# A change to a kernel

A Trainium2 kernel in raw Bass. Each change is traced through the code before it is run; then its result is given, and at the end why.

## The inputs

From the reference program:

~~~python
kernel_name = 'mk_decoder_postln_d1_seqx_r8_4ce92a'
~~~

The reference program's inputs, by name, type and shape:

~~~text
x: float32 [16, 64, 256]
ctx_512: float32 [16, 64, 64]
L0_attn_slope_rate: float32 [16, 1, 1]
L0_attn_w_qkv: float32 [256, 6144]
L0_attn_w_gate: float32 [256, 2048]
L0_attn_w_out: float32 [2048, 256]
L0_attn_rms_weight: float32 [2048]
L0_xattn_Wc: float32 [256, 256]
L0_xattn_bc: float32 [256]
L0_ffn_Wg: float32 [8, 256]
L0_ffn_w1: float32 [8, 704, 256]
L0_ffn_w3: float32 [8, 704, 256]
L0_ffn_w2: float32 [8, 256, 704]
~~~

## The kernel

This version passes the check below. Parts that the changes do not touch are left out, as marked.

~~~python
from contextlib import ExitStack
import concourse.bass as bass
import concourse.mybir as mybir
from concourse.alu_op_type import AluOpType as ALU
ACT = mybir.ActivationFunctionType
F32 = mybir.dt.float32
F32R = mybir.dt.float32r
I32 = mybir.dt.int32
U32 = mybir.dt.uint32
AX_X = mybir.AxisListType.X
P = 128
BATCHES, SEQ, HID = 16, 64, 256
T = BATCHES * SEQ
KT = HID // P
TT = T // P
H, D = 16, 128
HALF = 512
TH = HALF // P
PAIRS = H // 2
STEPS = 2 * H
GROUPS, HD = 4, 16
XH = GROUPS * 4
CTX = GROUPS * HD
ROWS = 32
NR = P // ROWS
E, INTER = 8, 704
ITILES = -(-INTER // P)
HB = INTER // 2
ITAIL = INTER - (ITILES - 1) * P
SLOTS = 4
MIN_TILES = 2 * T // P
MAX_TILES = MIN_TILES + E - 1
EPS_RMS = 1e-6
EPS_LN = 1e-5
def decoder_layer(nc, d):
    with ExitStack() as ctx:
        def sb(name, shape, dt=F32):
            return ctx.enter_context(nc.sbuf_tensor(name, shape, dt))
        def psum(name):
            return ctx.enter_context(nc.psum_tensor(name, [P, 512], F32))
        def sem(name):
            return ctx.enter_context(nc.semaphore(name))
        acc = sb("acc", [P, TT, HID])
        rms_w = sb("rms_w", [P, H])
        slope = sb("slope", [P, H])
        ident = sb("ident", [P, P])
        ones = sb("ones", [P, P])
        before = sb("before", [P, P])
        mhalf = sb("mhalf", [P, TT])
        eps_ln = sb("eps_ln", [P, 1])
        x_rows = sb("x_rows", [P, TT, HID])
        x2 = sb("x2", [P, TT, HID])
        k_all = sb("k_all", [P, BATCHES, 2, P])
        v_all = sb("v_all", [P, BATCHES, GROUPS, 2 * HD])
        wc = sb("wc", [P, KT, HID])
        wg = sb("wg", [P, KT, E])
        bc = sb("bc", [P, HID])
        st1 = sb("st1", [P, TT, 6])
        mv1 = sb("mv1", [P, TT, 2])
        rs1 = sb("rs1", [P, TT])
        z2 = [sb(f"z2_{i}", [P, HID]) for i in range(2)]
        st2 = sb("st2", [P, TT, 6])
        mv2 = sb("mv2", [P, TT, 2])
        rs2 = sb("rs2", [P, TT])
        x1T = [sb(f"x1T_{i}", [P, KT, P]) for i in range(2)]
        prob = [sb(f"prob{i}", [P, XH, SEQ]) for i in range(2)]
        pmax = sb("pmax", [P, XH])
        prob_sum = [sb(f"prob_sum{i}", [P, XH]) for i in range(2)]
        prec = [sb(f"prec{i}", [P, XH]) for i in range(2)]
        probT = [sb(f"probT{i}", [P, 4, P]) for i in range(2)]
        xo = sb("xo", [P, HID])
        xoT = sb("xoT", [P, KT, P])
        x2T = sb("x2T", [P, KT, P])
        ms = sb("ms", [P, TT])
        zero = sb("zero", [P, HID])
        numbers = sb("numbers", [P, MAX_TILES + 1])
        base = sb("base", [P, E])
        logit = sb("logit", [P, TT, E])
        best = sb("best", [P, TT, E])
        best_at = sb("best_at", [P, TT, E], U32)
        chosen = sb("chosen", [P, TT, 2])
        pick = sb("pick", [P, TT, 2, E])
        both = sb("both", [P, TT, E])
        sofar = sb("sofar", [P, TT + 1, E])
        pos = sb("pos", [P, TT, E])
        pos_of = sb("pos_of", [P, TT, 2, E])
        slot_of = sb("slot_of", [P, TT, 2], U32)
        slot = [sb(f"slot{i}", [P, TT], U32) for i in range(2)]
        lower = sb("lower", [P, TT])
        upper = sb("upper", [P, TT])
        ratio = sb("ratio", [P, TT])
        w_best = [sb(f"w_best{i}", [P, TT]) for i in range(2)]
        w_part = sb("w_part", [P, 4, TT])
        weight = [sb(f"weight{i}", [P, TT]) for i in range(2)]
        counts = sb("counts", [P, E])
        more = sb("more", [P, E, TT])
        tiles_of = sb("tiles_of", [P, E])
        run = [sb(f"run{i}", [P, E]) for i in range(2)]
        past = sb("past", [P, MAX_TILES + 1, E - 1])
        skip = sb("skip", [P, E - 1])
        skips = sb("skips", [P, MAX_TILES + 1, E - 1])
        row_f = sb("row_f", [P, MAX_TILES + 1])
        expert = sb("expert", [P, MAX_TILES + 1])
        wrap = sb("wrap", [P, MAX_TILES + 1])
        halves_of = sb("halves_of", [P, 2, MIN_TILES])
        pairs_f = sb("pairs_f", [P, 2])
        row = sb("row", [P, MAX_TILES + 1], I32)
        place = sb("place", [P, MAX_TILES + 1], I32)
        need = sb("need", [P, MAX_TILES + 1], I32)
        free_at = sb("free_at", [P, E], I32)
        seen = sb("seen", [P, 3])
        last_odd = sb("last_odd", [P, 1], I32)
        stores_lo = sb("stores_lo", [P, 2], I32)
        stores_all = sb("stores_all", [P, 2], I32)
        x_sorted = nc.dram_tensor("x_sorted", (E * T, HID), F32, kind="Internal").ap()
        y_sorted = nc.dram_tensor("y_sorted", (E * T, HID), F32, kind="Internal").ap()
        rms_r = sb("rms_r", [P, TT])
        region = ExitStack()
        def early(name, shape, dt=F32):
            return region.enter_context(nc.sbuf_tensor(name, shape, dt))
        ctx_rows = early("ctx_rows", [P, BATCHES, CTX])
        x_raw = early("x_raw", [P, KT, T])
        xh = early("xh", [P, KT, T], F32R)
        xl = early("xl", [P, KT, T], F32R)
        wa_raw = [early(f"w{a}_raw", [P, KT, 3, D]) for a in range(2)]
        wv_raw = early("wv_raw", [P, KT, 2, D])
        wo_raw = early("wo_raw", [P, 2, HID])
        wa_h = [early(f"w{a}_h", [P, KT, 3, D], F32R) for a in range(2)]
        wa_l = [early(f"w{a}_l", [P, KT, 3, D], F32R) for a in range(2)]
        wv_h = early("wv_h", [P, KT, 2 * D], F32R)
        wv_l = early("wv_l", [P, KT, 2 * D], F32R)
        wo_s = early("wo_s", [P, 2, HID])
        dist = early("dist", [P, P])
        visible = early("visible", [P, P])
        decay = early("decay", [P, H, P])
        qT = [early(f"qT{i}", [P, HALF]) for i in range(2)]
        kT = [early(f"kT{i}", [P, HALF]) for i in range(2)]
        tg = [early(f"tg{i}", [P, HALF]) for i in range(2)]
        pT = [early(f"pT{i}", [P, HALF]) for i in range(2)]
        v_sb = [early(f"v{c}", [P, TH, 2, D]) for c in range(2)]
        go = [early(f"go{a}", [P, T]) for a in range(2)]
        o_sq = [early(f"o_sq{i}", [P, HALF]) for i in range(2)]
        sq_acc = early("sq_acc", [P, T])
        region.close()
# ... lines 145 to 156 left out
        sc_all = ctx.enter_context(nc.psum_tensor("ps_qkgv", [P, NR, 512], F32))
# ... lines 158 to 195 left out
        s_x1t, s_x1T = sem("x1_turned"), sem("x1T_ready")
        s_sc, s_mx, s_sub, s_pe = sem("cross_scores"), sem("row_max"), sem("max_off"), sem("exp_done")
        s_pr = sem("sum_inverse")
        s_pt, s_pT = [sem(f"prob_turned{i}") for i in range(2)], [sem(f"probT_ready{i}") for i in range(2)]
        s_pvx, s_xo = sem("cross_values"), sem("xo_ready")
# ... lines 201 to 225 left out
        CROSS_STEPS = range(-4, TT + 2)
        def has(p):
            return 0 <= p < TT
        def expert_steps(eng, last, stage):
            stage(-1, 1, False, True, False)
            stage(0, 0, True, True, False)
            stage(1, 1, True, True, True)
            stage(2, 0, True, True, True)
            with eng.Fori(3, last, 2) as i:
                stage(i, 1, True, True, True)
                stage(i + 1, 0, True, True, True)
            stage(last, 1, True, True, True)
            stage(last + 1, 0, True, False, True)
            stage(last + 2, 1, False, False, True)
        def later(i, n):
            return i >= n if isinstance(i, int) else n <= 3
        def one(t, i):
            return t[0:1, i:i + 1] if isinstance(i, int) else t[0:1, bass.ds(i, 1)]
        @block.sync
        def _(sp):
# ... lines 246 to 279 left out
            sp.wait_ge(s_zt, 1)
            for rows in (x_sorted, y_sorted):
                sp.dma_start(rows.rearrange("(p t) n -> p t n", p=P),
                             zero[:, None, :].to_broadcast([P, E * TT, HID])).then_inc(s_xz, 16)
            def load_expert(e):
                for dst, src in ((w13[:, e % SLOTS, :, :], d["w13"][e]),
                                 (w2[:, e % SLOTS, 0:ITILES - 1, :], d["w2a"][e]),
                                 (w2[0:ITAIL, e % SLOTS, ITILES - 1, :], d["w2b"][e])):
                    sp.dma_start(dst, src).then_inc(s_we, 16)
                sp.wait_ge(s_we, 48 * (e + 1))
# ... lines 290 to 295 left out
                sp.wait_ge(s_yd, ready)
                load_expert(e)
            for half in range(2):
                ts = slice(half * TT // 2, (half + 1) * TT // 2)
                sp.wait_ge(s_x3, (half + 1) * TT // 2)
                sp.dma_start(d["out"].rearrange("(t p) n -> p t n", p=P)[:, ts, :], acc[:, ts, :]).then_inc(s_out, 16)
            sp.wait_ge(s_out, 32)
        @block.scalar
        def _(act):
            act.wait_ge(s_arg, 1)
            nc.scalar.activation(decay[:, :, :], decay[:, :, :], ACT.Exp).then_inc(s_exp, 1)
            def values(n_v, c, part, wait_free, it):
                act.wait_ge(s_pv, n_v + 1)
                if wait_free:
                    act.wait_ge(s_o, 4 * it - 1 + c)
                nc.scalar.activation(v_sb[c][:, 2 * part:2 * part + 2, :, :],
                                     ps_v[:, :].rearrange("p (j a e) -> p j a e", j=2, a=2),
                                     ACT.Silu).then_inc(s_v, 1)
            def step(it, s, first):
                n = 4 * it + s
                par = s % 2
                act.wait_ge(s_pq, n + 1)
                if not (first and s < 2):
                    act.wait_ge(s_s, n - 1)
                nc.scalar.activation(qT[par][:, :], ps_q[:, :], ACT.Silu).then_inc(s_q, 1)
                if s < 2:
                    values(4 * it + 2 * s, s, 0, not first, it)
                act.wait_ge(s_pk, n + 1)
                nc.scalar.activation(kT[par][:, :], ps_k[:, :], ACT.Silu).then_inc(s_k, 1)
                if s < 2:
                    values(4 * it + 2 * s + 1, s, 1, False, it)
                if not (first and s == 0):
                    act.wait_ge(s_go, n)
                    if not (first and s < 3):
                        act.wait_ge(s_sqa, n - 2)
                    nc.scalar.activation(o_sq[1 - par][:, :], ps_o[:, :], ACT.Square).then_inc(s_sq, 1)
                act.wait_ge(s_pg, n + 1)
                nc.scalar.activation(tg[par][:, :], ps_g[:, :], ACT.Tanh, scale=0.5).then_inc(s_g, 1)
            for s in range(4):
                step(0, s, True)
            with act.Fori(1, PAIRS) as it:
                for s in range(4):
                    step(it, s, False)
            act.wait_ge(s_go, STEPS)
            act.wait_ge(s_sqa, STEPS - 2)
            nc.scalar.activation(o_sq[(STEPS - 1) % 2][:, :], ps_o[:, :], ACT.Square).then_inc(s_sq, 1)
            def exponentials(q, heads):
                if heads[0] == 0:
                    act.wait_ge(s_sub, 2 * q + 2)
                    if q >= 2:
                        act.wait_ge(s_pr, q - 1)
                for h in heads:
                    ins = nc.scalar.activation(prob[q % 2][:, h, :], prob[q % 2][:, h, :], ACT.Exp,
                                               accum_out=prob_sum[q % 2][:, h:h + 1])
                if heads[-1] == XH - 1:
                    ins.then_inc(s_pe, 1)
            for p in CROSS_STEPS:
                if has(p + 3):
                    act.wait_ge(s_x1t, p + 4)
                    if p + 2 >= 1:
                        act.wait_ge(s_sc, p + 2)
                    nc.scalar.activation(x1T[(p + 3) % 2][:, :, :].rearrange("p k t -> p (k t)"),
                                         ps_o[:, 0:HID], ACT.Copy, scale=HD ** -0.5).then_inc(s_x1T, 1)
                if has(p - 1):
                    act.wait_ge(s_x2t, p)
                    if p >= 2:
                        act.wait_ge(s_rt, p - 1)
                    nc.scalar.activation(x2T[:, :, :].rearrange("p k t -> p (k t)"),
                                         ps_s[:, 0:HID], ACT.Copy).then_inc(s_x2T, 1)
                if has(p):
                    act.wait_ge(s_xot, p + 1)
                    if p >= 1:
                        act.wait_ge(s_wcd, p)
                    nc.scalar.activation(xoT[:, :, :].rearrange("p k t -> p (k t)"),
                                         ps_x[:, 0:HID], ACT.Copy).then_inc(s_xoT, 1)
                for b, heads in enumerate((range(0, 8), range(8, 12), range(12, XH))):
                    if has(p + 2):
                        exponentials(p + 2, heads)
                    if has(p + 1) and b < 2:
                        act.wait_ge(s_pt[b], p + 2)
                        if p >= 0:
                            act.wait_ge(s_pvx, p + 1)
                        nc.scalar.activation(probT[b][:, :, :].rearrange("p j t -> p (j t)"),
                                             ps_pt[b][:, :], ACT.Copy).then_inc(s_pT[b], 1)
            act.wait_ge(s_dif, 1)
            nc.scalar.activation(ratio[:, :], ratio[:, :], ACT.Exp).then_inc(s_rexp, 1)
            act.wait_ge(s_row, 1)
            last = act.value_load(last_odd[0:1, 0:1], min_val=MIN_TILES - 4, max_val=MAX_TILES - 5) + 3
            act.wait_ge(s_scat, 2 * TT * 16)
            def load_tile(r, par):
                act.dma_start(xt_rows[par][:, :], x_sorted[bass.ds(r, P), :]).then_inc(s_xt[par], 16)
            def row_at(i):
                return act.value_load(one(row, i), min_val=0, max_val=E * T - P)
            for i in range(2):
                load_tile(row_at(i), i)
            def expert_stage(i, par, h, t, y):
                nxt = 1 - par
                if h and t:
                    r = row_at(i + 2)
                if y:
                    r_y = row_at(i - 1)
                if h and t:
                    act.wait_ge(s_tt, i + 1)
                    load_tile(r, par)
                if h:
                    for c in range(2):
                        act.wait_ge(s_h[c], i + 1)
                        if later(i, 1):
                            act.wait_ge(s_hm[c], i)
                        nc.scalar.activation(act_h[:, c * HB:(c + 1) * HB], sc_all[:, 2 * c, 0:HB], ACT.Silu
                                             ).then_inc(s_si[c], 1)
                if t:
                    act.wait_ge(s_tt, i + 2)
                    if later(i, 1):
                        act.wait_ge(s_h[1], i)
                    nc.scalar.activation(xtT[nxt][:, :, :].rearrange("p k t -> p (k t)"), ps_x1[:, 0:HID], ACT.Copy
                                         ).then_inc(s_tT, 1)
                if y:
                    act.wait_ge(s_yr, i)
                    act.dma_start(y_sorted[bass.ds(r_y, P), :], y_rows[nxt][:, :]).then_inc(s_yst[nxt], 16)
                if h:
                    act.wait_ge(s_ht, i + 1)
                    if later(i, 1):
                        act.wait_ge(s_yd, i)
                    nc.scalar.activation(hidT[par][:, 0:4, :].rearrange("p k t -> p (k t)"), ps_s[:, :], ACT.Copy
                                         ).then_inc(s_hT[0], 1)
            expert_steps(act, last, expert_stage)
        @block.gpsimd
        def _(pool):
            nc.gpsimd.iota(dist[:, :], pattern=[[1, P]], base=0, channel_multiplier=-1,
                           allow_small_or_imprecise_dtypes=True).then_inc(s_dist, 1)
            nc.gpsimd.memset(visible[:, :], 1.0).then_inc(s_vis, 1)
            pool.wait_ge(s_vis, 1)
            nc.gpsimd.affine_select(out=visible[:, :], in_=visible[:, :], compare_op=ALU.is_ge, fill=0.0,
                                    base=0, pattern=[[1, P]], channel_multiplier=-1).then_inc(s_vis, 1)
            pool.wait_ge(s_vis, 2)
            nc.gpsimd.memset(visible[0:SEQ, SEQ:P], 0.0).then_inc(s_vis, 1)
            pool.wait_ge(s_dist, 1)
            pool.wait_ge(s_vis, 3)
            nc.gpsimd.tensor_tensor(dist[:, :], dist[:, :], visible[:, :], ALU.mult).then_inc(s_dist, 1)
            nc.gpsimd.memset(sq_acc[:, :], 0.0).then_inc(s_zero, 1)
            nc.gpsimd.memset(acc[:, :, :], 0.0).then_inc(s_zero, 1)
            pool.wait_ge(s_zero, 1)
            def add_squares(n, s):
                c = s % 2
                half = sq_acc[:, c * HALF:(c + 1) * HALF]
                pool.wait_ge(s_sq, n + 1)
                if not isinstance(n, int) or n >= 2:
                    pool.wait_ge(s_sqa, n - 1)
                nc.gpsimd.tensor_tensor(half, half, o_sq[s % 2][:, :], ALU.add).then_inc(s_sqa, 1)
            for s in range(4):
                add_squares(s, s)
            nc.gpsimd.memset(k_all[:, :, :, :], 0.0).then_inc(s_kz, 1)
            nc.gpsimd.memset(v_all[:, :, :, :], 0.0).then_inc(s_vz, 1)
            nc.gpsimd.memset(zero[:, :], 0.0).then_inc(s_zt, 1)
            nc.gpsimd.iota(numbers[:, :], pattern=[[1, MAX_TILES + 1]], base=0, channel_multiplier=0,
                           allow_small_or_imprecise_dtypes=True).then_inc(s_rc, 1)
            nc.gpsimd.iota(base[:, :], pattern=[[T, E]], base=0, channel_multiplier=0,
                           allow_small_or_imprecise_dtypes=True).then_inc(s_rc, 1)
            nc.gpsimd.memset(sofar[:, 0, :], 0.0).then_inc(s_rc, 1)
# ... lines 456 to 469 left out
            for hh in range(2):
                rows = slice(hh * SEQ, (hh + 1) * SEQ)
                pool.wait_ge(s_va, 1) if hh else pool.wait_ge(s_sqa, STEPS)
                nc.gpsimd.tensor_copy(v_all[rows, :, :, hh * HD:(hh + 1) * HD],
                                      ctx_rows[rows, :, :].rearrange("p b (g d) -> p b g d", g=GROUPS)
                                      ).then_inc(s_va, 1)
            def inv_root(out, var, eps_ready, done, count, eps):
                if eps is not None:
                    nc.gpsimd.tensor_tensor(var, var, eps, ALU.add).then_inc(eps_ready, 1)
                    pool.wait_ge(eps_ready, count)
                nc.gpsimd.tensor_tensor(out, var, mhalf[:, 0:out.shape[1]], ALU.pow).then_inc(done, 1)
            pool.wait_ge(s_const, 4)
            pool.wait_ge(s_ms, 1)
            pool.wait_ge(s_va, 2)
            inv_root(rms_r[:, :], ms[:, :], None, s_rms, 1, None)
            pool.wait_ge(s_wl, 48)
            for p in CROSS_STEPS:
                if has(p + 4):
                    q = p + 4
                    pool.wait_ge(s_m1, q + 1)
                    inv_root(rs1[:, q:q + 1], mv1[:, q, 1:2], s_e1, s_r1, q + 1, eps_ln[:, :])
                    pool.wait_ge(s_x1, q + 1)
                    nc.gpsimd.tensor_tensor(acc[:, q, :], x_rows[:, q, :], bc[:, :], ALU.add).then_inc(s_x1b, 1)
                if has(p - 2):
                    q = p - 2
                    pool.wait_ge(s_pos, q + 1)
                    nc.gpsimd.tensor_tensor(pos_of[:, q, :, :], pick[:, q, :, :],
                                            pos[:, q, None, :].to_broadcast([P, 2, E]), ALU.mult
                                            ).then_inc(s_po2, 1)
                    for n, half in enumerate((4, 2, 1)):
                        pool.wait_ge(s_po2, 4 * q + n + 1)
                        nc.gpsimd.tensor_tensor(pos_of[:, q, :, 0:half], pos_of[:, q, :, 0:half],
# ... lines 502 to 507 left out
                    for k in range(2):
                        pool.indirect_dma_start(
                            out=x_sorted, out_offset=bass.IndirectOffsetOnAxis(ap=slot_of[:, q, k:k + 1], axis=0),
                            in_=x2[:, q, :], in_offset=None).then_inc(s_scat, 16)
                if has(p):
                    pool.wait_ge(s_m2, p + 1)
                    inv_root(rs2[:, p:p + 1], mv2[:, p, 1:2], s_e2, s_r2, p + 1, eps_ln[:, :])
            def gather(k, t):
                pool.indirect_dma_start(out=y_got[k][:, t, :], out_offset=None, in_=y_sorted,
                                        in_offset=bass.IndirectOffsetOnAxis(ap=slot[k][:, t:t + 1], axis=0)
                                        ).then_inc(s_ga[k][t], 16)
            def stored(counts, nth):
                n = [pool.value_load(counts[0:1, par:par + 1], min_val=0, max_val=16 * MAX_TILES)
                     for par in range(2)]
                for par in range(2):
                    pool.wait_ge(s_yst[par], n[par])
                nc.gpsimd.tensor_tensor(seen[:, nth - 1:nth], ones[:, 0:1], ones[:, 0:1], ALU.add).then_inc(s_seen, 1)
                pool.wait_ge(s_seen, nth)
# ... lines 526 to 539 left out
        def _(dve):
# ... lines 541 to 545 left out
            def split_a(i, a, base):
                dve.wait_ge(s_wa[a], 16 * i + 16)
                nc.vector.tensor_copy(wa_h[a][:, :, :, :], wa_raw[a][:, :, :, :]).then_inc(s_hi, 1)
                dve.wait_ge(s_hi, base)
                nc.vector.tensor_tensor(wa_l[a][:, :, :, :], wa_raw[a][:, :, :, :], wa_h[a][:, :, :, :],
                                        ALU.subtract).then_inc(s_wasp[a], 1)
            def split_v(i, base):
                raw = wv_raw[:, :, :, :].rearrange("p k a e -> p k (a e)")
                dve.wait_ge(s_wv, 16 * i + 16)
                nc.vector.tensor_copy(wv_h[:, :, :], raw).then_inc(s_hi, 1)
                dve.wait_ge(s_hi, base)
                nc.vector.tensor_tensor(wv_l[:, :, :], raw, wv_h[:, :, :], ALU.subtract).then_inc(s_wvsp, 1)
# ... lines 558 to 560 left out
            dve.wait_ge(s_dist, 2)
            nc.vector.tensor_scalar(slope[:, :], slope[:, :], -1.0, None, ALU.mult).then_inc(s_arg_pre, 1)
            dve.wait_ge(s_arg_pre, 1)
            nc.vector.tensor_tensor(decay[:, :, :], dist[:, None, :].to_broadcast([P, H, P]),
                                    slope[:, :, None].to_broadcast([P, H, P]), ALU.mult).then_inc(s_arg, 1)
            dve.wait_ge(s_exp, 1)
            nc.vector.tensor_tensor(decay[:, :, :], decay[:, :, :],
                                    visible[:, None, :].to_broadcast([P, H, P]), ALU.mult).then_inc(s_decay, 1)
            def mask(m, s, it_of, early):
                dve.wait_ge(s_s, m + 1)
                if not early:
                    dve.wait_ge(s_o, m - 1)
                a = s // 2
                head = decay[:, bass.ds(2 * it_of + a, 1), :] if not isinstance(it_of, int) \
                    else decay[:, 2 * it_of + a:2 * it_of + a + 1, :]
                nc.vector.tensor_tensor(pT[s % 2][:, :].rearrange("p (j i) -> p j i", j=TH),
                                        ps_s[:, :].rearrange("p (j i) -> p j i", j=TH),
                                        head.to_broadcast([P, TH, P]), ALU.mult).then_inc(s_p, 1)
            def gate(m, s):
                a, c = s // 2, s % 2
                dve.wait_ge(s_o, m + 1)
                dve.wait_ge(s_g, m + 1)
                nc.vector.scalar_tensor_tensor(out=go[a][:, c * HALF:(c + 1) * HALF], in0=tg[s % 2][:, :],
                                               scalar=1.0, in1=ps_o[:, :], op0=ALU.add, op1=ALU.mult
                                               ).then_inc(s_go, 1)
            def add_out(i, c):
                for b in range(2):
                    dve.wait_ge(s_y[b], 2 * i + c + 1)
                    part = acc[:, TH * c + 2 * b:TH * c + 2 * b + 2, :].rearrange("p t n -> p (t n)")
                    nc.vector.tensor_tensor(part, part, ps_y[b][:, :], ALU.add).then_inc(s_ya[b], 1)
            def step(it, s, first):
                n = 4 * it + s
                last_it = it - 1 if s == 0 else it
                if not (first and s == 0):
                    mask(n - 1, (s - 1) % 4, last_it, first and s < 3)
                if s == 0:
                    if not first:
                        dve.wait_ge(s_pg, n)
                    split_a(it, 1, 3 * it + 4)
                if not (first and s == 0):
                    if not first and s in (1, 2):
                        dve.wait_ge(s_y[1], 2 * it - 1 + s - 1)
                    gate(n - 1, (s - 1) % 4)
                if s < 2 and not first:
                    add_out(it - 1, s)
            def scale_out(it):
                dve.wait_ge(s_wo, 16 * it + 16)
                for a in range(2):
                    r = rms_w[:, 2 * it + a:2 * it + a + 1] if isinstance(it, int) \
                        else rms_w[:, bass.ds(2 * it + a, 1)]
                    ins = nc.vector.tensor_scalar(wo_s[:, a, :], wo_raw[:, a, :], r, 0.5, ALU.mult, ALU.mult)
                ins.then_inc(s_wosc, 1)
            def pair(it, first, last):
                for s in range(4):
                    step(it, s, first)
                    if s == 0 and first:
                        dve.wait_ge(s_zero, 2)
                    if s == 2:
                        if not last:
                            dve.wait_ge(s_pg, 4 * it + 2)
                            split_a(it + 1, 0, 3 * it + 5)
                        scale_out(it)
                    if s == 3 and not last:
                        dve.wait_ge(s_pv, 4 * it + 4)
                        split_v(it + 1, 3 * it + 6)
            pair(0, True, False)
            with dve.Fori(1, PAIRS - 1) as it:
                pair(it, False, False)
            pair(PAIRS - 1, False, True)
            mask(STEPS - 1, 3, PAIRS - 1, False)
            add_out(PAIRS - 1, 0)
            gate(STEPS - 1, 3)
            add_out(PAIRS - 1, 1)
            dve.wait_ge(s_pms, 1)
            nc.vector.tensor_scalar(ms[:, :], ps_x[:, 0:TT], 1.0 / (H * D), EPS_RMS, ALU.mult, ALU.add
                                    ).then_inc(s_ms, 1)
            dve.wait_ge(s_xr, 16)
            dve.wait_ge(s_va, 2)
            dve.wait_ge(s_kl, 16 * 16)
            dve.wait_ge(s_rms, 1)
            for b in range(2):
                dve.wait_ge(s_ya[b], 2 * PAIRS)
            tt, tred = nc.vector.tensor_tensor, nc.vector.tensor_reduce
            for p in CROSS_STEPS:
                if has(p + 4):
                    q = p + 4
                    nc.vector.scalar_tensor_tensor(out=acc[:, q, :], in0=acc[:, q, :], scalar=rms_r[:, q:q + 1],
                                                   in1=x_rows[:, q, :], op0=ALU.mult, op1=ALU.add).then_inc(s_z1, 1)
                    dve.wait_ge(s_z1, q + 1)
                    nc.vector.bn_stats(st1[:, q, :], acc[:, q, :]).then_inc(s_b1, 1)
                    dve.wait_ge(s_b1, q + 1)
                    nc.vector.bn_aggr(mv1[:, q, :], st1[:, q, :]).then_inc(s_m1, 1)
                if has(p - 1):
                    q = p - 1
                    dve.wait_ge(s_r2, q + 1)
                    nc.vector.tensor_scalar(x2[:, q, :], z2[q % 2][:, :], mv2[:, q, 0:1], rs2[:, q:q + 1],
                                            ALU.subtract, ALU.mult).then_inc(s_x2, 1)
                if has(p + 1):
                    q = p + 1
                    dve.wait_ge(s_pe, q + 1)
                    nc.vector.reciprocal(prec[q % 2][:, :], prob_sum[q % 2][:, :]).then_inc(s_pr, 1)
                if has(p + 4):
                    q = p + 4
                    dve.wait_ge(s_r1, q + 1)
                    nc.vector.tensor_scalar(x_rows[:, q, :], acc[:, q, :], mv1[:, q, 0:1], rs1[:, q:q + 1],
                                            ALU.subtract, ALU.mult).then_inc(s_x1, 1)
                if has(p):
                    dve.wait_ge(s_pvx, p + 1)
                    dve.wait_ge(s_pr, p + 1)
                    if p >= 1:
                        dve.wait_ge(s_xot, p)
                    for b in range(2):
                        rows = slice(b * SEQ, (b + 1) * SEQ)
                        src = ps_x[:, :].rearrange("p (j b h d) -> p j b h d", b=2, h=2, d=HD)[rows, :, b, :, :]
                        tt(xo[rows, :].rearrange("p (j h d) -> p j h d", h=2, d=HD), src,
                           prec[p % 2][rows, :].rearrange("p (j h) -> p j h", h=2)[:, :, :, None]
                           .to_broadcast([SEQ, XH // 2, 2, HD]), ALU.mult).then_inc(s_xo, 1)
                if has(p - 2):
                    q = p - 2
                    dve.wait_ge(s_cnt, q + 1)
                    tt(pos[:, q, :], ps_x1[:, E:2 * E], base[:, :], ALU.add).then_inc(s_pos, 1)
                if has(p + 2):
                    q = p + 2
                    dve.wait_ge(s_sc, q + 1)
                    tred(pmax[:, :].rearrange("p (r c) -> p r c", r=NR),
                         sc_all[:, :, 0:2 * P].rearrange("p r (c t) -> p r c t", t=SEQ), AX_X, ALU.max
                         ).then_inc(s_mx, 1)
                    dve.wait_ge(s_mx, q + 1)
                    if q >= 2:
                        dve.wait_ge(s_pt[1], q - 1)
                    for f in range(2):
                        tt(prob[q % 2][:, 8 * f:8 * f + 8, :].rearrange("p (r h) t -> p r h t", r=NR),
                           sc_all[:, :, f * P:(f + 1) * P].rearrange("p r (h t) -> p r h t", h=2),
                           pmax[:, :].rearrange("p (r f h) -> p r f h", r=NR, f=2)[:, :, f, :, None]
                           .to_broadcast([P, NR, 2, SEQ]), ALU.subtract).then_inc(s_sub, 1)
                if has(p - 1):
                    q = p - 1
                    dve.wait_ge(s_rt, q + 1)
                    nc.vector.tensor_copy(logit[:, q, :], ps_x1[:, 0:E]).then_inc(s_lg, 1)
                    dve.wait_ge(s_lg, q + 1)
                    nc.vector.max(best[:, q, :], logit[:, q, :]).then_inc(s_sort, 1)
                    dve.wait_ge(s_sort, q + 1)
                    nc.vector.max_index(best_at[:, q, :], best[:, q, :], logit[:, q, :]).then_inc(s_at, 1)
                    dve.wait_ge(s_at, q + 1)
                    nc.vector.tensor_copy(chosen[:, q, :], best_at[:, q, 0:2]).then_inc(s_ch, 1)
                    dve.wait_ge(s_ch, q + 1)
                    tt(pick[:, q, :, :], numbers[:, None, 0:E].to_broadcast([P, 2, E]),
                       chosen[:, q, :, None].to_broadcast([P, 2, E]), ALU.is_equal).then_inc(s_pk2, 1)
                    dve.wait_ge(s_pk2, q + 1)
                    tt(both[:, q, :], pick[:, q, 0, :], pick[:, q, 1, :], ALU.add).then_inc(s_both, 1)
                    dve.wait_ge(s_both, 2 * q + 1)
                    tt(sofar[:, q + 1, :], sofar[:, q, :], both[:, q, :], ALU.add).then_inc(s_both, 1)
                if has(p):
                    dve.wait_ge(s_wcd, p + 1)
                    dve.wait_ge(s_x1b, p + 1)
                    tt(z2[p % 2][:, :], ps_x[:, 0:HID], acc[:, p, :], ALU.add).then_inc(s_z2, 1)
                    dve.wait_ge(s_z2, p + 1)
                    nc.vector.bn_stats(st2[:, p, :], z2[p % 2][:, :]).then_inc(s_b2, 1)
                    dve.wait_ge(s_b2, p + 1)
                    nc.vector.bn_aggr(mv2[:, p, :], st2[:, p, :]).then_inc(s_m2, 1)
            made = [0]
            def table_step(ins):
                made[0] += 1
                ins.then_inc(s_r, 1)
                dve.wait_ge(s_r, made[0])
            ts1 = nc.vector.tensor_scalar
            NT = MAX_TILES + 1
            dve.wait_ge(s_tot, 1)
            table_step(nc.vector.tensor_copy(counts[:, :], ps_s[:, 0:E]))
            table_step(ts1(counts[:, :], counts[:, :], 1.0 / P, None, ALU.mult))
            table_step(tt(more[:, :, :], counts[:, :, None].to_broadcast([P, E, TT]),
                          numbers[:, None, 0:TT].to_broadcast([P, E, TT]), ALU.is_gt))
            table_step(tred(tiles_of[:, :], more[:, :, :], AX_X, ALU.add))
            src = tiles_of
            for i, hop in enumerate((1, 2, 4)):
                dst = run[i % 2]
                nc.vector.tensor_copy(dst[:, 0:hop], src[:, 0:hop])
                table_step(tt(dst[:, hop:], src[:, hop:], src[:, 0:E - hop], ALU.add))
                src = dst
            end = src
            table_step(tt(past[:, :, :], end[:, None, 0:E - 1].to_broadcast([P, NT, E - 1]),
                          numbers[:, :, None].to_broadcast([P, NT, E - 1]), ALU.is_le))
            table_step(ts1(skip[:, :], tiles_of[:, 0:E - 1], -float(P), float(T), ALU.mult, ALU.add))
            table_step(tt(skips[:, :, :], past[:, :, :], skip[:, None, :].to_broadcast([P, NT, E - 1]), ALU.mult))
            table_step(tred(row_f[:, :], skips[:, :, :], AX_X, ALU.add))
            table_step(nc.vector.scalar_tensor_tensor(out=row_f[:, :], in0=numbers[:, :], scalar=float(P),
                                                      in1=row_f[:, :], op0=ALU.mult, op1=ALU.add))
            ts1(row[:, :], row_f[:, :], float(E * T - P), None, ALU.min)
            table_step(ts1(halves_of[:, 0, :], numbers[:, 0:MIN_TILES], 2.0, end[:, E - 1:E], ALU.mult, ALU.is_le))
            table_step(tred(pairs_f[:, 0:1], halves_of[:, 0, :], AX_X, ALU.add))
            ts1(last_odd[:, :], pairs_f[:, 0:1], 2.0, -6.0, ALU.mult, ALU.add).then_inc(s_row, 1)
# ... lines 752 to 757 left out
            table_step(tred(pairs_f[:, 1:2], halves_of[:, 1, :], AX_X, ALU.add))
            ts1(stores_lo[:, 0:1], pairs_f[:, 1:2], 16.0, None, ALU.mult)
            table_step(tt(w_part[:, 0, 0:1], end[:, E - 2:E - 1], pairs_f[:, 1:2], ALU.subtract))
            ts1(stores_lo[:, 1:2], w_part[:, 0, 0:1], 16.0, None, ALU.mult)
            ts1(stores_all[:, 0:1], pairs_f[:, 0:1], 16.0, None, ALU.mult)
            ts1(stores_all[:, 1:2], pairs_f[:, 0:1], 16.0, -16.0, ALU.mult, ALU.add)
            ts1(free_at[:, :], end[:, :], 1.0, None, ALU.add).then_inc(s_tab, 1)
            dve.wait_ge(s_po2, 4 * TT)
            tt(slot[0][:, :], pos_of[:, :, 0, 0], pos_of[:, :, 1, 0], ALU.min)
            tt(slot[1][:, :], pos_of[:, :, 0, 0], pos_of[:, :, 1, 0], ALU.max).then_inc(s_ordered, 1)
            steps_w = [0]
            def weight_step(ins):
                steps_w[0] += 1
                ins.then_inc(s_w, 1)
                dve.wait_ge(s_w, steps_w[0])
# ... lines 773 to 775 left out
            dve.wait_ge(s_rexp, 1)
            weight_step(ts1(w_best[0][:, :], ratio[:, :], 1.0, None, ALU.add))
            weight_step(nc.vector.reciprocal(w_best[0][:, :], w_best[0][:, :]))
            weight_step(tt(w_best[1][:, :], w_best[0][:, :], ratio[:, :], ALU.mult))
            tt(w_part[:, 0, :], w_best[0][:, :], lower[:, :], ALU.mult)
# ... lines 781 to 826 left out
        def _(pe):
            mm = nc.tensor.matmul
            def halves(wh, wl, xh_, xl_):
                return [(wl, xh_), (wh, xl_), (wh, xh_)]
            def project(bank, a, which, c, done):
                toks = slice(c * HALF, (c + 1) * HALF)
                passes = [(w, x, k) for w, x in ((wa_l[a], xh), (wa_h[a], xl), (wa_h[a], xh)) for k in range(KT)]
                for i, (w, x, k) in enumerate(passes):
                    ins = mm(bank[:, :], w[:, k, which, :], x[:, k, toks],
                             start=(i == 0), stop=(i == len(passes) - 1))
                ins.then_inc(done, 1)
            def values(n_v, c, part):
                if not isinstance(n_v, int) or n_v > 0:
                    pe.wait_ge(s_v, n_v)
                passes = [(x, w, k) for x, w in ((xh, wv_l), (xl, wv_h), (xh, wv_h)) for k in range(KT)]
                for j in range(2):
                    t0 = c * HALF + (2 * part + j) * P
                    for i, (x, w, k) in enumerate(passes):
                        ins = mm(ps_v[:, 2 * j * D:2 * (j + 1) * D], x[:, k, t0:t0 + P], w[:, k, :],
                                 start=(i == 0), stop=(i == len(passes) - 1))
                ins.then_inc(s_pv, 1)
            def scores(m, par):
                pe.wait_ge(s_q, m + 1)
                pe.wait_ge(s_k, m + 1)
                if not isinstance(m, int) or m > 0:
                    pe.wait_ge(s_p, m)
                for j in range(TH):
                    t = slice(j * P, (j + 1) * P)
                    ins = mm(ps_s[:, t], kT[par][:, t], qT[par][:, t], start=True, stop=True)
                ins.then_inc(s_s, 1)
            def attend(m, s, it_of):
                a, c = s // 2, s % 2
                pe.wait_ge(s_p, m + 1)
                pe.wait_ge(s_v, 4 * it_of + 2 * c + 2)
                if not isinstance(m, int) or m > 0:
                    pe.wait_ge(s_sq, m)
                for j in range(TH):
                    t = slice(j * P, (j + 1) * P)
                    ins = mm(ps_o[:, t], v_sb[c][:, j, a, :], pT[s % 2][:, t], start=True, stop=True)
                ins.then_inc(s_o, 1)
            def out_product(i, c):
                pe.wait_ge(s_go, 4 * i + 3 + c)
                pe.wait_ge(s_wosc, i + 1)
                for b in range(2):
                    if not (isinstance(i, int) and i == 0 and c == 0):
                        pe.wait_ge(s_ya[b], 2 * i + c)
                    for t in range(2):
                        t0 = (TH * c + 2 * b + t) * P
                        for a in range(2):
                            ins = mm(ps_y[b][:, t * HID:(t + 1) * HID], go[a][:, t0:t0 + P], wo_s[:, a, :],
                                     start=(a == 0), stop=(a == 1))
                    ins.then_inc(s_y[b], 1)
            def step(it, s, first):
                n = 4 * it + s
                a, c = s // 2, s % 2
                lag, lag_s, lag_it = n - 1, (s - 1) % 4, (it - 1 if s == 0 else it)
                started = not (first and s == 0)
                if c == 0:
                    pe.wait_ge(s_wasp[a], it + 1)
# ... lines 886 to 901 left out
                project(ps_g, a, 2, c, s_pg)
                if s < 2 and not first:
                    out_product(it - 1, s)
            pe.wait_ge(s_xs, 1)
# ... lines 906 to 926 left out
            def turn(bank, src, done, n=KT):
                for k in range(n):
                    ins = nc.tensor.transpose(bank[:, k * P:(k + 1) * P], src(k), ident[:, :])
                ins.then_inc(done, 1)
            for p in CROSS_STEPS:
                if has(p):
                    pe.wait_ge(s_pe, p + 1)
                    if p >= 1:
                        pe.wait_ge(s_x2T, p - 1) if p >= 2 else None
                        pe.wait_ge(s_x1T, min(p + 3, TT))
                    elif p == 0:
                        pe.wait_ge(s_x1T, 3)
                    for b in range(2):
                        if p >= 1:
                            pe.wait_ge(s_pT[b], p)
                        turn(ps_pt[b], lambda j: prob[p % 2][:, 8 * b + 2 * j:8 * b + 2 * j + 2, :]
                             .rearrange("p h t -> p (h t)"), s_pt[b], 4)
                if has(p + 3):
                    q = p + 3
                    pe.wait_ge(s_x1, q + 1)
                    if has(p):
                        pe.wait_ge(s_pT[1], p + 1)
                    elif q >= 1:
                        pe.wait_ge(s_x1T, q)
                    turn(ps_o, lambda k: x_rows[:, q, k * P:(k + 1) * P], s_x1t)
                if has(p):
                    for b in range(2):
                        pe.wait_ge(s_pT[b], p + 1)
                    if p >= 1:
                        pe.wait_ge(s_z2, p)
                    for j in range(XH // 2):
                        f, r = j // NR, j % NR
                        ins = mm(ps_x[:, 64 * j:64 * j + 64], probT[f][:, r, :],
                                 v_all[:, 2 * p:2 * p + 2, 2 * f + r // 2, :], start=True, stop=True)
                    ins.then_inc(s_pvx, 1)
                if has(p - 1):
                    q = p - 1
                    pe.wait_ge(s_x2, q + 1)
                    if has(p):
                        pe.wait_ge(s_pT[0], p + 1)
                    else:
                        pe.wait_ge(s_x2T, q)
                    turn(ps_s, lambda k: x2[:, q, k * P:(k + 1) * P], s_x2t)
                if has(p - 2):
                    q = p - 2
                    pe.wait_ge(s_both, 2 * q + 2)
                    pe.wait_ge(s_lg, q + 1)
                    mm(ps_x1[:, E:2 * E], ones[:, :], sofar[:, q, :], start=True, stop=False)
                    mm(ps_x1[:, E:2 * E], before[:, :], both[:, q, :], start=False, stop=True).then_inc(s_cnt, 1)
                if has(p + 2):
                    q = p + 2
                    pe.wait_ge(s_x1T, q + 1)
                    if q >= 1:
                        pe.wait_ge(s_sub, 2 * q)
                    for f in range(2):
                        for b in range(2):
                            for r in range(NR):
                                rows = slice(r * ROWS, (r + 1) * ROWS)
                                cols = slice(b * SEQ, (b + 1) * SEQ)
                                ins = mm(ps_sc[r][cols, f * P:(f + 1) * P], x1T[q % 2][rows, f, cols],
                                         k_all[rows, 2 * q + b, f, :], start=True, stop=True)
                    ins.then_inc(s_sc, 1)
                if has(p):
                    pe.wait_ge(s_xo, 2 * p + 2)
                    turn(ps_x, lambda k: xo[:, k * P:(k + 1) * P], s_xot)
                if has(p - 1):
                    q = p - 1
                    pe.wait_ge(s_x2T, q + 1)
# ... lines 995 to 998 left out
                    ins.then_inc(s_rt, 1)
                if has(p):
                    pe.wait_ge(s_xoT, p + 1)
                    for k in range(KT):
# ... lines 1003 to 1008 left out
            def expert_stage(i, par, h, t, y):
# ... lines 1010 to 1030 left out
                if y:
# ... lines 1032 to 1036 left out
                    for k in range(ITILES):
                        rows = P if k < ITILES - 1 else ITAIL
                        ins = mm(ps_x[:, 0:HID], hidT[nxt][0:rows, k, :],
                                 w2[0:rows, bass.ds(at1, 1), k, :].rearrange("p a n -> p (a n)"),
                                 start=(k == 0), stop=(k == ITILES - 1))
                    ins.then_inc(s_yd, 1)
                if h:
# ... lines 1044 to 1048 left out
                    for k in range(ITILES):
                        rows = P if k < ITILES - 1 else ITAIL
                        bank, col = (ps_s, k) if k < 4 else (ps_o, k - 4)
                        ins = nc.tensor.transpose(bank[0:rows, col * P:(col + 1) * P], hid[:, k * P:k * P + rows],
                                                  ident[:, :])
                    ins.then_inc(s_ht, 1)
            expert_steps(pe, last, expert_stage)
def kernel(**inputs):
# ... lines 1057 to 1084 left out
    for name, a in arrays.items():
        a = np.ascontiguousarray(a)
        sent[f"in_{name}"] = a
        d[name] = nc.dram_tensor(f"in_{name}", a.shape, mybir.dt.from_np(a.dtype), kind="ExternalInput").ap()
    d["out"] = nc.dram_tensor("out_x", (T, HID), F32, kind="ExternalOutput").ap()
# ... lines 1090 to 1093 left out
~~~

## The check

Each version is built for the chip and then run in the instruction-level simulator with its race detector on. The run must end, and the outputs must be finite and agree with the reference within bounds. A version can fail by a data race, a semaphore race, a deadlock, NaN or inf, wrong values, a read of memory that it has not written, or a refusal by the build. The simulator fills memory that was never written with NaN and refuses most reads of bytes that still belong to an earlier tile. The race detector takes semaphore waits and drains, with what follows from them, as order. Queue order serves between TensorE's matmuls and transposes, except in the row-tile case below; on another engine it does not order a compute instruction's write after an earlier compute instruction's read, whatever the distance. It also counts as data races, when nothing orders them, two engines on one PSUM bank and 32-partition quadrant, reads included; two matmuls from different row tiles of one tiling mode into one bank and quadrant; and two Pool instructions in which different Q7 cores both read or both write the same 16 partitions, the cores being counted from each operand's start partition. A wait on an engine's compute instruction covers its earlier compute instructions. Most reads of SBUF or PSUM bytes last written under another tensor's name are refused, padding included.

## Change 1, to the kernel above

~~~diff
--- before.py
+++ after.py
@@ -66,7 +66,7 @@
         prob = [sb(f"prob{i}", [P, XH, SEQ]) for i in range(2)]
         pmax = sb("pmax", [P, XH])
         prob_sum = [sb(f"prob_sum{i}", [P, XH]) for i in range(2)]
-        prec = [sb(f"prec{i}", [P, XH]) for i in range(2)]
+        prec = sb("prec", [P, XH])
         probT = [sb(f"probT{i}", [P, 4, P]) for i in range(2)]
         xo = sb("xo", [P, HID])
         xoT = sb("xoT", [P, KT, P])
@@ -368,15 +368,17 @@
                         act.wait_ge(s_wcd, p)
                     nc.scalar.activation(xoT[:, :, :].rearrange("p k t -> p (k t)"),
                                          ps_x[:, 0:HID], ACT.Copy).then_inc(s_xoT, 1)
-                for b, heads in enumerate((range(0, 8), range(8, 12), range(12, XH))):
-                    if has(p + 2):
-                        exponentials(p + 2, heads)
-                    if has(p + 1) and b < 2:
+                if has(p + 2):
+                    exponentials(p + 2, range(0, XH // 2))
+                if has(p + 1):
+                    for b in range(2):
                         act.wait_ge(s_pt[b], p + 2)
                         if p >= 0:
                             act.wait_ge(s_pvx, p + 1)
                         nc.scalar.activation(probT[b][:, :, :].rearrange("p j t -> p (j t)"),
                                              ps_pt[b][:, :], ACT.Copy).then_inc(s_pT[b], 1)
+                if has(p + 2):
+                    exponentials(p + 2, range(XH // 2, XH))
             act.wait_ge(s_dif, 1)
             nc.scalar.activation(ratio[:, :], ratio[:, :], ACT.Exp).then_inc(s_rexp, 1)
             act.wait_ge(s_row, 1)
@@ -655,16 +657,13 @@
                     dve.wait_ge(s_r2, q + 1)
                     nc.vector.tensor_scalar(x2[:, q, :], z2[q % 2][:, :], mv2[:, q, 0:1], rs2[:, q:q + 1],
                                             ALU.subtract, ALU.mult).then_inc(s_x2, 1)
-                if has(p + 1):
-                    q = p + 1
-                    dve.wait_ge(s_pe, q + 1)
-                    nc.vector.reciprocal(prec[q % 2][:, :], prob_sum[q % 2][:, :]).then_inc(s_pr, 1)
                 if has(p + 4):
                     q = p + 4
                     dve.wait_ge(s_r1, q + 1)
                     nc.vector.tensor_scalar(x_rows[:, q, :], acc[:, q, :], mv1[:, q, 0:1], rs1[:, q:q + 1],
                                             ALU.subtract, ALU.mult).then_inc(s_x1, 1)
                 if has(p):
+                    nc.vector.reciprocal(prec[:, :], prob_sum[p % 2][:, :]).then_inc(s_pr, 1)
                     dve.wait_ge(s_pvx, p + 1)
                     dve.wait_ge(s_pr, p + 1)
                     if p >= 1:
@@ -673,7 +672,7 @@
                         rows = slice(b * SEQ, (b + 1) * SEQ)
                         src = ps_x[:, :].rearrange("p (j b h d) -> p j b h d", b=2, h=2, d=HD)[rows, :, b, :, :]
                         tt(xo[rows, :].rearrange("p (j h d) -> p j h d", h=2, d=HD), src,
-                           prec[p % 2][rows, :].rearrange("p (j h) -> p j h", h=2)[:, :, :, None]
+                           prec[rows, :].rearrange("p (j h) -> p j h", h=2)[:, :, :, None]
                            .to_broadcast([SEQ, XH // 2, 2, HD]), ALU.mult).then_inc(s_xo, 1)
                 if has(p - 2):
                     q = p - 2
~~~

### Trace

1. The diff, hunk by hunk.
 - Hunk 1: `prec` goes from two buffers `prec{i}` [128,16] to one `prec`.
 - Hunk 2: in the ScalarE loop, heads 0-7 run first, then both `probT` copies, then heads 8-15. It touches `prob`, `prob_sum`, `ps_pt`, `probT`, `s_sub`, `s_pr`, `s_pe`, `s_pt`, `s_pT`, `s_pvx`.
 - Hunk 3: in the VectorE loop the block under `has(p + 1)` with `dve.wait_ge(s_pe, q + 1)` and the reciprocal is removed. A reciprocal of `prob_sum[p % 2]` is placed first under `has(p)`, with no `s_pe` wait.
 - Hunk 4: the `xo` product reads the single `prec`.

2. Hunk 1, single `prec`. VectorE at trip p writes `prec` and then reads it in two products. At trip p+1 it writes `prec` again. Is the write at p+1 ordered after the reads at p? The products increment `s_xo` to 2p+2. TensorE waits with `pe.wait_ge(s_xo, 2 * p + 2)` before turning `xo`. The context product for p follows on TensorE, and VectorE ends trip p with `dve.wait_ge(s_wcd, p + 1)`. The increment of `s_wcd` is in left-out lines, but TensorE waits on `s_xoT` at p+1 just before it, and the ScalarE copy into `xoT` takes its input from that turn of `xo`. That chain covers the reads, so the rewrite is ordered. The read after write within one trip has `dve.wait_ge(s_pr, p + 1)`. The Trainium skill's Vector engine page says the drain alone would not make that read safe; the wait is present.

3. Hunk 2, wait counts. `CROSS_STEPS` is -4..9 with TT = 8. `exponentials(q, range(0, 8))` has heads[0] == 0, so it waits `s_sub` >= 2q+2, and for q >= 2 `s_pr` >= q-1. `exponentials(q, range(8, 16))` ends at 15 == XH-1, so `s_pe` rises once per q. All 16 heads are still written.

4. Hunk 2, cycles. ScalarE trip -1: the `x1T` copy for q=2 makes `s_x1T` 3. The first half of exp(1) then needs `s_sub` >= 4 from VectorE trip -1. After that ScalarE waits `s_pt[0]` >= 1, from TensorE trip 0, which needs `s_pe` >= 1 (ScalarE trip -2) and `s_x1T` >= 3, both met.
 Trip 0: exp(2) needs `s_sub` >= 6 and `s_pr` >= 1, from VectorE trip 0. VectorE's reciprocal there waits for nothing of ScalarE, and `s_pvx` >= 1 needs `s_pT` at 1, from ScalarE trip -1. The `probT` copies at trip 0 need `s_pt` >= 2, from TensorE trip 1, which needs `s_pe` >= 2 (second half of exp(1), trip -1) and `s_x1T` >= 4 (trip 0, earlier).
 Last: trip 6 copies for p+1 = 7 need `s_pt` >= 8, with `s_pe` >= 8 given at trip 5. Nothing waits in a circle.

5. Hunk 2, overwrites. exp(q) writes `prob_sum[q % 2]`, last read by reciprocal(q-2). `s_pr` >= q-1 counts exactly that reciprocal, now issued at VectorE trip q-2, before the `s_sub` increments for q. The `probT` copies keep their `s_pvx` wait at p+1.

6. Hunk 3: is the reciprocal's read of `prob_sum[p % 2]` ordered after exp(p) without `s_pe`? The later waits `s_pvx` and `s_pr` stand behind the reciprocal, so they cannot order its read. Only waits before it count. exp(p) is issued on ScalarE at trip p-2.
 For p >= 1, VectorE ended trip p-1 with `s_wcd` >= p. TensorE had waited `s_xoT` >= p, produced by ScalarE at trip p-1, later in its queue than exp(p). A wait on that copy covers earlier ScalarE instructions. Example p=3: `s_xoT` >= 3 is the trip 2 copy, exp(3) was trip 1. Last, p=7: the copy at trip 6, exp(7) at trip 5. These trips are ordered.

7. First trip, p=0: no `s_wcd` wait has yet run. Waits on VectorE before the reciprocal:
 - Trip -2, q=0: `s_sc` >= 1, `s_mx` >= 1, before exp(0) may even begin.
 - Trip -1: `s_z1`, `s_b1` and `s_r1` at 4 for q=3; then `s_sc` >= 2, `s_mx` >= 2 for q=1; `if q >= 2` skips `s_pt[1]`.
 - Trip 0: `s_z1`, `s_b1`, `s_r1` at 5.
 `has(p - 1)` is false until p=1, so no `s_r2` wait.

8. Does any of these lead back to exp(0)? `s_sc` >= 2 comes from TensorE trip -1, which waited `s_x1T` >= 2, `s_sub` >= 2 and `s_x1` >= 3. `s_x1T` = 2 is the ScalarE copy for q=1 at trip -2. In that trip the copy stands before `exponentials(0, ...)`, so it does not cover it. The copy at trip -1 (`s_x1T` = 3) would, but TensorE first waits for 3 at trip 0, and VectorE waits on a TensorE trip 0 result only at `s_pvx` >= 1, behind the reciprocal. `s_r1` >= 5 comes from GpSimd, whose loop waits up to there are `s_m1` and `s_x1`, both VectorE's. The `s_sub` and `s_m1` links are VectorE's own. No path exists from the 16 accumulating ACTIVATEs of exp(0) to the read of `prob_sum[0]`.

9. Does timing hide it? About sixteen short ACTIVATEs with accumulators run against roughly two trips of VectorE work. The ScalarE writes may well land first, in which case the values are right. The detector goes by semaphore order, so the pair remains unordered. If VectorE arrives first, unwritten bytes would be read, a less certain outcome.

10. Hunk 4: `prec[rows, :]` has 64 partitions and the same shape after rearrangement; it is a VectorE read of SBUF and legal. Space shrinks by 64 bytes a partition.

11. Weighing: single `prec` and the new ScalarE order close on `s_wcd`, `s_pr` and `s_pe`. The removed `dve.wait_ge(s_pe, q + 1)` is replaced for p >= 1 by the chain through `s_xoT` and `s_wcd`, but for p = 0 nothing replaces it. The forecast is a data race between ScalarE's accumulator writes to `prob_sum0` and VectorE's reciprocal at trip 0, present on every schedule; a read of unwritten memory is only the timing-dependent alternative.

Verdict before the run: it fails with a data race (chance of passing: 6 in 100).

### Result

The version failed with a data race.

~~~text
RaceCondition: Single-core race (core 0)
READ(prob_sum0) without proper synchronization with prior op WRITE(prob_sum0) which is Activation instruction #164, but this READ is only synchronized with Activation instructions through #163.
Prior Instruction I-319 : ACT Activation wait:S[max_off]>=2 out=[dt.float32@prob0_set:[[1024, 128], [1, 64]], dt.float32@prob_sum0_set:[[16, 128], [1, 1]]] in=[dt.float32@prob0_set:[[1024, 128], [1, 64]], 0, 1, 0] func=ActivationFunctionType.Exp 
Current Instruction I-1638 : DVE Reciprocal out=[dt.float32@prec_set:[[16, 128], [1, 16]]] in=[dt.float32@prob_sum0_set:[[16, 128], [1, 16]]]  update:S[sum_inverse]++1
~~~

## Trying a fix

Steps 7 and 8 found this: I-319, Activation #164, is the first head of exp(0) writing `prob_sum0`; I-1638 is trip 0's reciprocal, ordered only through #163. A repair can supply a wait on `s_pe` before that read, in the reciprocal's new place, which keeps the single `prec`.

~~~diff
--- before.py
+++ after.py
@@ -664,4 +664,5 @@
                                             ALU.subtract, ALU.mult).then_inc(s_x1, 1)
                 if has(p):
+                    dve.wait_ge(s_pe, p + 1)
                     nc.vector.reciprocal(prec[:, :], prob_sum[p % 2][:, :]).then_inc(s_pr, 1)
                     dve.wait_ge(s_pvx, p + 1)
~~~

`s_pe` rises once per exp(q), on its last head, so `p + 1` covers all sixteen sums of exp(p). The new risk is a circle: exp(p) ends in ScalarE trip p-2, behind `probT` copies that need only TensorE trip p-1, which needs VectorE work up to trip p-1. None needs VectorE trip p. Rewrites of `prec` stay ordered through `s_xo` and `s_wcd`, the latter resting partly on left-out lines. A pass is expected. Chance of passing: 94 in 100.

The patched version passed the check.

The run confirms that one wait is enough for the check; on a chip the patched version was not run. The patch cures the fault, and the single `prec` and the new ScalarE order both stay. For p >= 1 the wait likely repeats order that `s_wcd` already gives, so a wait at p = 0 alone might do, but that rests on left-out lines and was not tried.

## Why change 1 failed

The deciding rule, in the Trainium skill's architecture page, is that the engines synchronize only through semaphores; the check takes semaphore waits and drains, with what follows from them, as order. Before the change `dve.wait_ge(s_pe, q + 1)` stood ahead of the reciprocal and protected the read. A count of `s_pe` comes from the last head's ACTIVATE, and a wait on it covers the earlier ones. A chip has the same hazard: an early read takes bytes of `prob_sum0` that exp(0) has not yet written. Whether timing usually hides it there was not run.

The trace in hindsight. The forecast was right, and for the real cause. Steps 7 and 8 decided it: they follow VectorE's waits before the p = 0 reciprocal and stop the chain at the `x1T` copy for q = 1, just where the message stops. Their lists are not complete: step 7 leaves out the waits of trip -2 on `s_z1`, `s_b1` and `s_r1` at 3 and those of earlier trips, and step 8 leaves out GpSimd's wait on its own `s_e1`. None of these leads back to exp(0).

Step 9 is false in "roughly two trips of VectorE work": after the `s_sub` increments for q = 0, late in trip -2, only trip -1 and the opening of trip 0 precede the reciprocal, a little over one trip.

Steps 2 and 6 lean on the left-out `s_wcd` increment. The patched version keeps the single `prec` and the new ScalarE order and passes, so the doubts of steps 2 to 5 are settled for the checker. No second fault showed.

To carry over. When a consumer is moved and its wait is deleted, list the waits that stand before its new place and follow each to the last producer instruction it covers, the first trip separately. Later trips may be ordered by a loop-carried chain that the first trip lacks.
